# A change to a kernel

A Trainium2 kernel in Tile. Each change is traced through the code before it is run; then its result is given, and at the end why.

## The inputs

The reference program's inputs, by name, type and shape:

~~~text
L0_attn_hidden_states: float32 [2, 1024, 256]
L0_attn_Wq: float32 [2048, 256]
L0_attn_Wk: float32 [512, 256]
L0_attn_Wv: float32 [512, 256]
L0_attn_Wo: float32 [256, 2048]
L0_ffn_gate_w: float32 [64, 256]
L0_ffn_w_gate_up: float32 [64, 352, 256]
L0_ffn_w_down: float32 [64, 256, 176]
L0_ffn_ws_gate_up: float32 [704, 256]
L0_ffn_ws_down: float32 [256, 352]
~~~

## The kernel

This version passes the check below.

~~~python
import math
from contextlib import ExitStack, nullcontext
import concourse.bass as bass
import concourse.tile as tile
from concourse import mybir
from concourse.ap import dram_disjoint_views
from concourse.masks import make_identity
from concourse._compat import with_exitstack
F32 = mybir.dt.float32
F32R = mybir.dt.float32r
BF16 = mybir.dt.bfloat16
I32 = mybir.dt.int32
U32 = mybir.dt.uint32
AF = mybir.ActivationFunctionType
ALU = mybir.AluOpType
AX = mybir.AxisListType
PSUM = bass.MemoryType.PSUM
DRAM = bass.MemoryType.DRAM
B, S, H = 2, 1024, 256
NH, NKV, HD = 16, 4, 128
NG = NH // NKV
P = 128
NT = B * S // P
TPB = S // P
NE, TOPK, FF, SFF = 64, 6, 176, 352
F0, F1 = 112, 64
CAP = 2048
ROW = H + 1 + 2 * TOPK
WROW = 4 * FF + 2 * H
NACC = 3
NLAST = 2
LASTJ = 60
SUMLAG = 5
YR = NT * P + P
NST = 2
OVAT = 32
NTAU = 96
NTHR = (CAP - 2 * P) // P
SCH = ((0, 128), (128, 128), (256, 96))
CH = 256
NCH = S // CH
NEG = -3.0e38
LAG = 2
DOROUTE = True
LASTO = [(0, 7), (1, 6), (2, 5), (3, 4)]
NSH = 2
QORD = (0, 2, 1, 3)
RORD = ((0, 1, 2),)
def merge(tick, *streams):
    tot = [max(sum(c for c, _ in s), 1e-9) for s in streams]
    pos = [0] * len(streams)
    done = [0.0] * len(streams)
    while True:
        best, at = None, None
        for k, s in enumerate(streams):
            if pos[k] < len(s):
                f = (done[k] + 0.5 * s[pos[k]][0]) / tot[k]
                if best is None or f < best:
                    best, at = f, k
        if at is None:
            return
        c, fn = streams[at][pos[at]]
        fn()
        tick()
        done[at] += c
        pos[at] += 1
@with_exitstack
def tile_kernel(ctx, tc, xT, xr, wqkv, wo, rope, gate, wexp, wsgu, wsd, out):
    nc = tc.nc
    pe, dve, act, pool, sp = nc.tensor, nc.vector, nc.scalar, nc.gpsimd, nc.sync
    const = ctx.enter_context(tc.tile_pool(name="const", bufs=1))
    ident = const.tile([P, P], F32, name="ident")
    make_identity(nc, ident)
    accb = const.tile([P, NT, H], F32, name="accb")
    acc = [accb[:, t, :] for t in range(NT)]
    sm = ctx.enter_context(tc.tile_pool(name="sm", bufs=3))
    px = ctx.enter_context(tc.tile_pool(name="px", bufs=2))
    pk = ctx.enter_context(tc.tile_pool(name="pk", bufs=2))
    attn = ctx.enter_context(ExitStack())
    xh = [px.tile([P, 2, S], F32R, tag="xh", name=f"xh{b}") for b in range(B)]
    xl = [px.tile([P, 2, S], F32R, tag="xl", name=f"xl{b}") for b in range(B)]
    pw = attn.enter_context(tc.tile_pool(name="pw", bufs=1))
    mask = pw.tile([P, S], BF16, name="mask")
    dve.memset(mask, 0.0)
    pool.affine_select(
        mask[:, S - P :], mask[:, S - P :], pattern=[[-1, P]], compare_op=ALU.is_ge, fill=NEG,
        base=0, channel_multiplier=1,
    )
    ropet = pw.tile([P, 2, S], F32, name="ropet")
    pq = attn.enter_context(tc.tile_pool(name="pq", bufs=2))
    pr = attn.enter_context(tc.tile_pool(name="pr", bufs=2))
    ppt = attn.enter_context(tc.tile_pool(name="ppt", bufs=3))
    pp = attn.enter_context(tc.tile_pool(name="pp", bufs=11))
    ps_s = attn.enter_context(tc.tile_pool(name="ps_s", bufs=3, space=PSUM))
    ps_t = attn.enter_context(tc.tile_pool(name="ps_t", bufs=2, space=PSUM))
    ps_v = attn.enter_context(tc.tile_pool(name="ps_v", bufs=1, space=PSUM))
    ps_m = attn.enter_context(tc.tile_pool(name="ps_m", bufs=2, space=PSUM))
    def pcopy(out_, in_):
        pool.tensor_scalar(out_, in_, 1.0, 0.0, ALU.mult, ALU.add)
    def split(hi, lo, src, eh, el):
        eh(hi, src)
        el(lo, src, hi.bitcast(F32), ALU.subtract)
    def load_split(src, hi, lo, nm):
        _, a, n = src.shape
        for j in range(a):
            for c in range(0, n, 512):
                e = min(n, c + 512)
                st = pp.tile([P, e - c], F32, tag="p", name=f"st{nm}{j}_{c}")
                sp.dma_start(st, src[:, j, c:e])
                act.copy(hi[:, j, c:e], st)
                dve.tensor_tensor(lo[:, j, c:e], st, hi[:, j, c:e].bitcast(F32), ALU.subtract)
    def load_wkv(g):
        wh = pw.tile([P, 2, 256], F32R, tag="wkh", name=f"wkh{g}")
        wl = pw.tile([P, 2, 256], F32R, tag="wkl", name=f"wkl{g}")
        load_split(wqkv[g][:, :, 512:768], wh, wl, f"wk{g}")
        wv = pw.tile([P, 2, 2, P], F32R, tag="wv", name=f"wv{g}")
        pcopy(wv[:, :, 0, :], wh[:, :, 128:256].bitcast(F32))
        pcopy(wv[:, :, 1, :], wl[:, :, 128:256].bitcast(F32))
        WKV[g] = (wh, wl, wv)
    def load_wq(g):
        wh = pw.tile([P, 2, 512], F32R, tag="wqh", name=f"wqh{g}")
        wl = pw.tile([P, 2, 512], F32R, tag="wql", name=f"wql{g}")
        load_split(wqkv[g][:, :, 0:512], wh, wl, f"wq{g}")
        WQ[g] = (wh, wl)
    def load_wo(g):
        def v(t):
            return t.rearrange("p (a h) o -> p a (h o)", a=2)
        oh = pw.tile([P, NG, H], F32R, tag="oh", name=f"oh{g}")
        ol = pw.tile([P, NG, H], F32R, tag="ol", name=f"ol{g}")
        load_split(v(wo[g]), v(oh), v(ol), f"o{g}")
        WO[g] = (oh, ol)
    def rope_slab(ps, tab, hi, lo, nm, eng=None):
        shp = list(ps.shape)
        eng = eng or pool
        raw = pr.tile(shp, F32, tag="raw", name=f"raw{nm}")
        act.copy(raw, ps)
        rot = pr.tile(shp, F32, tag="rot", name=f"rot{nm}")
        sp.dma_start(rot[0:64], raw[64:128])
        swap[0] = sp.dma_start(rot[64:128], raw[0:64])
        t = pr.tile(shp, F32, tag="t1", name=f"t{nm}")
        eng.tensor_tensor(t, raw, tab(0), ALU.mult)
        eng.tensor_tensor(rot, rot, tab(1), ALU.mult)
        eng.tensor_tensor(t, t, rot, ALU.add)
        def fin():
            (pcopy if steady[0] else act.copy)(hi, t)
            eng.tensor_tensor(lo, t, hi.bitcast(F32), ALU.subtract)
        later(LAG, fin)
    late = []
    swap, steady = [None], [False]
    def later(k, fn):
        late.append([k, fn])
    def tick():
        for e in late:
            e[0] -= 1
        while late and late[0][0] <= 0:
            late.pop(0)[1]()
    def flush():
        while late:
            late.pop(0)[1]()
    WKV, WQ, WO = {}, {}, {}
    KV = {}
    Q = {}
    def proj(ps, w, w0, xs):
        wh, wl = w[0], w[1]
        k = 0
        for hc in range(2):
            for wt, xt in ((wh, 0), (wh, 1), (wl, 0)):
                pe.matmul(ps, wt[:, hc, w0 : w0 + P], xs(xt, hc), start=(k == 0), stop=(k == 5))
                k += 1
    def kv_new(g, b):
        KV[g, b] = (
            pk.tile([P, S], F32R, tag="kh", name=f"kh{g}{b}"),
            pk.tile([P, S], F32R, tag="kl", name=f"kl{g}{b}"),
            pk.tile([P, TPB, P], F32R, tag="vh", name=f"vh{g}{b}"),
            pk.tile([P, TPB, P], F32R, tag="vl", name=f"vl{g}{b}"),
        )
    def k_part(g, b, c, eng=None):
        kh, kl, _, _ = KV[g, b]
        nm = f"k{g}{b}{c}"
        sl = slice(c * 512, (c + 1) * 512)
        ps = ps_m.tile([P, 512], F32, tag="m", name=f"ps{nm}")
        proj(ps, WKV[g], 0, lambda x, hc: (xh, xl)[x][b][:, hc, sl])
        rope_slab(ps, lambda j: ropet[:, j, sl], kh[:, sl], kl[:, sl], nm, eng)
    def v_part(g, b, c):
        _, _, vh, vl = KV[g, b]
        wv = WKV[g][2]
        nm = f"v{g}{b}{c}"
        ps = ps_m.tile([P, 2, 2, P], F32, tag="m", name=f"ps{nm}")
        for t in range(2):
            ts = slice((2 * c + t) * P, (2 * c + t + 1) * P)
            for hc in range(2):
                pe.matmul(ps[:, t], xh[b][:, hc, ts], wv[:, hc], start=(hc == 0), stop=False)
            for hc in range(2):
                pe.matmul(ps[:, t, 0], xl[b][:, hc, ts], wv[:, hc, 0], start=False, stop=(hc == 1))
        t2 = pr.tile([P, 2, P], F32, tag="vt", name=f"t{nm}")
        act.copy(t2, ps[:, :, 1, :])
        dve.tensor_tensor(t2, ps[:, :, 0, :], t2, ALU.add)
        hi, lo = vh[:, 2 * c : 2 * c + 2, :], vl[:, 2 * c : 2 * c + 2, :]
        act.copy(hi, t2)
        dve.tensor_tensor(lo, t2, hi.bitcast(F32), ALU.subtract)
    def q_part(g, b, j, hp, eng=None):
        nm = f"q{g}{b}{j}{hp}"
        if hp == 0:
            Q[g, b, j] = (
                pq.tile([P, NG, 2, P], F32R, tag="qh", name=f"qh{nm}"),
                pq.tile([P, NG, 2, P], F32R, tag="ql", name=f"ql{nm}"),
            )
        qh, ql = Q[g, b, j]
        def two(v):
            return v.rearrange("p (t n) -> p t n", n=P)[:, j : TPB - j : TPB - 1 - 2 * j, :]
        ps = ps_m.tile([P, 2, 2, P], F32, tag="m", name=f"ps{nm}")
        for k in range(2):
            proj(ps[:, k], WQ[g], (2 * hp + k) * P, lambda x, hc: two((xh, xl)[x][b][:, hc, :]))
        hs = slice(2 * hp, 2 * hp + 2)
        rope_slab(
            ps, lambda t: two(ropet[:, t, :]).unsqueeze(1).to_broadcast([P, 2, 2, P]),
            qh[:, hs], ql[:, hs], nm, eng,
        )
    scale = 1.0 / math.sqrt(HD)
    def scores_stream(g, b, i, st):
        kh, kl, _, _ = KV[g, b]
        j0 = min(i, TPB - 1 - i)
        qh, ql = Q[g, b, j0]
        qs = int(i != j0)
        L = (i + 1) * P
        nm = f"{g}{b}{i}"
        cut = 384 if L == 640 else 512
        nhalf = (L + cut - 1) // cut
        st["cut"] = cut
        st["l"] = l = sm.tile([P, nhalf, NG], F32, tag="l", name=f"l{nm}")
        st["p"] = []
        def head(h):
            pt = [pp.tile([P, 512], F32, tag="p", name=f"p{nm}{h}{j}") for j in range(nhalf)]
            st["p"].append(pt)
            mn = sm.tile([P, nhalf], F32, tag="mn", name=f"mn{nm}{h}", bufs=8)
            halves = []
            for j in range(nhalf):
                n = min(cut, L - cut * j)
                ks = slice(cut * j, cut * j + n)
                ps = ps_s.tile([P, 512], F32, tag="s", name=f"s{nm}{h}{j}")
                for k, (qt, kt) in enumerate(((qh, kh), (qh, kl), (ql, kh))):
                    pe.matmul(ps[:, :n], qt[:, h, qs, :], kt[:, ks], start=(k == 0), stop=(k == 2))
                m0 = S - L + cut * j
                dve.tensor_tensor_reduce(
                    ps[:, :n], ps[:, :n], mask[:, m0 : m0 + n], scale=-scale,
                    scalar=3.0e38 if j == 0 else mn[:, j - 1 : j], op0=ALU.add, op1=ALU.min,
                    accum_out=mn[:, j : j + 1],
                )
                halves.append((ps, ks, n))
            for j, (ps, ks, n) in enumerate(halves):
                act.activation(
                    pt[j][:, :n], ps[:, :n], AF.Exp, bias=mn[:, nhalf - 1 : nhalf], scale=-1.0,
                    accum_out=l[:, j, h : h + 1],
                )
        return [(3 * max(L / 2400.0, 0.107), lambda h=h: head(h)) for h in range(NG)]
    def av_stream(g, b, i, st):
        _, _, vh, vl = KV[g, b]
        nm = f"{g}{b}{i}"
        nk = i + 1
        pts = {}
        def trans(kb):
            kc = st["cut"] // P
            tp = ps_t.tile([P, NG, P], F32, tag="t", name=f"tp{nm}{kb}")
            for h in range(NG):
                pe.transpose(tp[:, h, :], st["p"][h][kb // kc][:, kb % kc * P : (kb % kc + 1) * P], ident)
            hi = ppt.tile([P, NG * P], F32R, tag="pth", name=f"pth{nm}{kb}")
            lo = ppt.tile([P, NG * P], F32R, tag="ptl", name=f"ptl{nm}{kb}")
            tf = tp.rearrange("p h q -> p (h q)")
            act.copy(hi, tf)
            dve.tensor_tensor(lo, tf, hi.bitcast(F32), ALU.subtract)
            pts[kb] = (hi, lo)
        def av(kb):
            if kb == 0:
                st["av"] = ps_v.tile([P, NG * P], F32, tag="av", name=f"av{nm}")
            hi, lo = pts.pop(kb)
            for k, (vt, pt) in enumerate(((vh, hi), (vh, lo), (vl, hi))):
                pe.matmul(
                    st["av"], vt[:, kb, :], pt, start=(kb == 0 and k == 0), stop=(kb == nk - 1 and k == 2)
                )
        def norm():
            l = st["l"]
            rl = st["rl"] = sm.tile([P, NG], F32, tag="rl", name=f"rl{nm}")
            if l.shape[1] == 1:
                dve.reciprocal(rl, l[:, 0, :])
            else:
                dve.tensor_tensor(rl, l[:, 0, :], l[:, 1, :], ALU.add)
                dve.reciprocal(rl, rl)
            hi = ppt.tile([P, NG, P], F32R, tag="ath", name=f"ath{nm}", bufs=2)
            lo = ppt.tile([P, NG, P], F32R, tag="atl", name=f"atl{nm}", bufs=2)
            a = st["av"].rearrange("p (h q) -> p h q", h=NG)
            act.copy(hi, a)
            dve.tensor_tensor(lo, a, hi.bitcast(F32), ALU.subtract)
            st["at"] = (hi, lo)
        s = []
        for kb in range(nk + 1):
            if kb < nk:
                s.append((0.44, lambda kb=kb: trans(kb)))
            if kb >= 1:
                s.append((0.65, lambda kb=kb - 1: av(kb)))
        s.append((0.0, norm))
        return s
    def out_stream(g, b, i, st):
        oh, ol = WO[g]
        nm = f"{g}{b}{i}"
        def pair(hp):
            hi, lo = st["at"]
            ps = ps_m.tile([P, 2, H], F32, tag="m", name=f"pso{nm}{hp}")
            a = acc[b * TPB + i]
            for j in range(2):
                h = 2 * hp + j
                for k, (at, ot) in enumerate(((hi, oh), (hi, ol), (lo, oh))):
                    pe.matmul(ps[:, j, :], at[:, h, :], ot[:, h, :], start=(k == 0), stop=(k == 2))
            for j in range(2):
                h = 2 * hp + j
                dve.scalar_tensor_tensor(a, ps[:, j, :], st["rl"][:, h : h + 1], a, ALU.mult, ALU.add)
        return [(0.65, lambda hp=hp: pair(hp)) for hp in range(2)]
    eps = const.tile([P, 1], F32, name="eps")
    dve.memset(eps, 1e-5)
    mhalf = const.tile([P, 1], F32, name="mhalf")
    dve.memset(mhalf, -0.5)
    io_s = const.tile([1, NE], BF16, name="io_s")
    pool.iota(io_s, pattern=[[CAP, NE]], base=0, channel_multiplier=0, allow_small_or_imprecise_dtypes=True)
    lgs = [const.tile([P, NE + 2], F32, name=f"lgs{k}") for k in range(2)]
    m6s = [const.tile([P, 8], F32, name=f"m6s{k}") for k in range(2)]
    for v in (*(v[:, NE:] for v in lgs), *(v[:, TOPK:] for v in m6s)):
        dve.memset(v, NEG)
    tok = const.tile([P, NT + 1], I32, name="tok")
    pool.iota(tok, pattern=[[P, NT + 1]], base=0, channel_multiplier=1)
    io_p = const.tile([NE, 1], F32, name="io_p")
    pool.iota(io_p, pattern=[[1, 1]], base=0, channel_multiplier=1, allow_small_or_imprecise_dtypes=True)
    io_t = const.tile([P, NTAU], F32, name="io_t")
    pool.iota(io_t, pattern=[[1, NTAU]], base=0, channel_multiplier=0, allow_small_or_imprecise_dtypes=True)
    thr = const.tile([P, NTHR], F32, name="thr")
    pool.iota(thr, pattern=[[P, NTHR]], base=2 * P, channel_multiplier=0, allow_small_or_imprecise_dtypes=True)
    row2 = const.tile([P, 1], F32, name="row2")
    pool.iota(row2, pattern=[[1, 1]], base=2 * P, channel_multiplier=1, allow_small_or_imprecise_dtypes=True)
    tri = const.tile([P, P], BF16, name="tri")
    dve.memset(tri, 1.0)
    pool.affine_select(
        tri, tri, pattern=[[1, P]], compare_op=ALU.is_gt, fill=0.0, base=0, channel_multiplier=-1
    )
    ones = const.tile([P, P], BF16, name="ones")
    dve.memset(ones, 1.0)
    cum = const.tile([P, NE], BF16, name="cum")
    dve.memset(cum, 0.0)
    gh = const.tile([P, 2, NE], F32R, name="gh")
    gl = const.tile([P, 2, NE], F32R, name="gl")
    pad = const.tile([P, ROW], F32, name="pad")
    dve.memset(pad, 0.0)
    dve.tensor_copy(pad[:, H : H + 1].bitcast(I32), tok[:, NT : NT + 1])
    dram = ctx.enter_context(tc.tile_pool(name="dram", bufs=1, space=DRAM))
    xg = dram.tile([NE * CAP, ROW], F32, name="xg")
    xgv = dram_disjoint_views(xg, NT * TOPK)
    yd = [dram.tile([YR, H], F32, name=f"yd{k}") for k in range(NACC + NLAST + 1)]
    def init_stream(step):
        r = []
        ne = NE // 16
        def put(dst, src):
            with tc.issue_after(swap[0].ins):
                sp.dma_start(dst, src)
        if step < 16:
            v = xg.rearrange("(e s p) c -> e p s c", s=CAP // P, p=P)
            def rows(e):
                for s_ in range(2):
                    put(v[e, :, s_, :], pad)
            r += [(0.1, lambda e=e: rows(e)) for e in range(step * ne, (step + 1) * ne)]
        elif step < 17 + NACC + NLAST:
            y = yd[step - 16].rearrange("(a p) c -> p a c", p=P)
            n = YR // P
            def zero(a0, a1):
                put(y[:, a0:a1, :], pad[:, 0:H].unsqueeze(1).to_broadcast([P, a1 - a0, H]))
            r += [(0.1, lambda a=a: zero(a, min(n, a + 5))) for a in range(0, n, 5)]
        return r
    def load_x(b, c0, c1):
        load_split(xT[b][:, :, c0:c1], xh[b][:, :, c0:c1], xl[b][:, :, c0:c1], f"x{b}")
    load_wkv(0)
    load_x(0, 0, 512)
    sp.dma_start(ropet[:, :, 0:512], rope[:, :, 0:512])
    load_wq(0)
    load_x(0, 512, 1024)
    sp.dma_start(ropet[:, :, 512:], rope[:, :, 512:])
    gb = [(0, 0), (0, 1), (1, 0), (2, 0), (3, 0), (1, 1), (2, 1), (3, 1)]
    pairs = [[(j, TPB - 1 - j) for j in range(TPB // 2)] for _ in gb]
    pairs[-1] = LASTO
    units = [(g, b, i) for (g, b), pr_ in zip(gb, pairs) for ij in pr_ for i in ij]
    n = len(units)
    def prep(step):
        g, b = gb[step // 4]
        j = step % 4
        r = []
        if step + 1 < n // 2:
            g2, b2 = gb[(step + 1) // 4]
            j2 = min(pairs[(step + 1) // 4][(step + 1) % 4])
            if g2 not in WQ:
                WQ.clear()
                load_wq(g2)
            r += [(1.3, lambda hp=hp: q_part(g2, b2, j2, hp)) for hp in range(2)]
        if step // 4 + 1 < len(gb):
            g3, b3 = gb[step // 4 + 1]
            if j == 0:
                if g3 not in WKV:
                    WKV.clear()
                    load_wkv(g3)
                kv_new(g3, b3)
            if step == 0:
                r += [(1.3, lambda c=c: k_part(g3, b3, c)) for c in range(2)]
                r += [(0.86, lambda c=c: v_part(g3, b3, c)) for c in range(4)]
            elif step > 3:
                r.append((0.86, lambda: v_part(g3, b3, j)))
                if j % 2 == 1:
                    r.append((1.3, lambda: k_part(g3, b3, j // 2)))
        return r
    kv_new(0, 0)
    k_part(0, 0, 0, dve)
    v_part(0, 0, 0)
    q_part(0, 0, 0, 0, dve)
    q_part(0, 0, 0, 1)
    with tc.issue_after(swap[0].ins):
        load_x(1, 0, 1024)
    k_part(0, 0, 1)
    for c in range(1, 4):
        v_part(0, 0, c)
    with tc.issue_after(swap[0].ins):
        for q4 in range(0, NT, 4):
            sp.dma_start(accb[:, q4 : q4 + 4, :], xr[q4 : q4 + 4].rearrange("t p h -> p t h"))
    x1T, tail = {}, {}
    def behind(eng):
        return tc.issue_after(tail[eng].ins) if eng in tail else nullcontext()
    def ln_stats(src, nm):
        st = sm.tile([P, 6], F32, tag="bst", name=f"bst{nm}")
        dve.bn_stats(st, src)
        mv = sm.tile([P, 2], F32, tag="mv", name=f"mv{nm}")
        dve.bn_aggr(mv, st)
        rs = sm.tile([P, 4], F32, tag="rs", name=f"rs{nm}")
        v, y, w, g = (rs[:, k : k + 1] for k in range(4))
        dve.tensor_scalar(v, mv[:, 1:2], 1e-5, None, ALU.add)
        dve.tensor_scalar(g.bitcast(I32), v.bitcast(I32), 1, None, ALU.logical_shift_right)
        dve.tensor_scalar(y.bitcast(I32), g.bitcast(I32), -1.0, float(0x5F3759DF), ALU.mult, ALU.add)
        for _ in range(3):
            dve.scalar_tensor_tensor(w, y, v, y, ALU.mult, ALU.mult)
            dve.tensor_scalar(w, w, -0.5, 1.5, ALU.mult, ALU.add)
            dve.tensor_tensor(y, y, w, ALU.mult)
        return mv, y
    def route_stream(t, last=False):
        st = {}
        b, ti = t // TPB, t % TPB
        ts = slice(ti % 4 * P, (ti % 4 + 1) * P)
        def psum(shp, nm):
            if last:
                return ps_s.tile(shp, F32, tag="s", name=nm)
            return ps_m.tile(shp, F32, tag="m", name=nm)
        def norm():
            mv, rs = ln_stats(acc[t], f"a{t}")
            dve.tensor_scalar(acc[t], acc[t], mv[:, 0:1], rs, ALU.subtract, ALU.mult)
            row = st["row"] = sm.tile([P, ROW], F32, tag="row", name=f"row{t}", bufs=4)
            act.copy(row[:, 0:H], acc[t])
            pool.tensor_copy(row[:, H : H + 1].bitcast(I32), tok[:, t : t + 1])
        def logits():
            if 0 not in x1T:
                t0 = [px.tile([P, 2, S], F32R, tag=tg, name=f"x1{tg}") for tg in ("xh", "xl")]
                for h in range(2):
                    x1T[h] = [v[:, :, h * 512 : (h + 1) * 512] for v in t0]
            if b == 1 and 2 not in x1T:
                for h, tgs in ((2, ("kh", "kl")), (3, ("vh", "vl"))):
                    x1T[h] = [pk.tile([P, 2, 512], F32R, tag=tg, name=f"x1{tg}") for tg in tgs]
            hi, lo = (v[:, :, ts] for v in x1T[t // 4])
            tp = psum([P, 2, P], f"tx{t}")
            for hc in range(2):
                pe.transpose(tp[:, hc, :], acc[t][:, hc * P : (hc + 1) * P], ident)
            act.copy(hi, tp)
            dve.tensor_tensor(lo, tp, hi.bitcast(F32), ALU.subtract)
            st["x"] = hi, lo
        def gates():
            hi, lo = st["x"]
            ps = psum([P, NE], f"lg{t}")
            k = 0
            for hc in range(2):
                for x, g in ((hi, gh), (hi, gl), (lo, gh)):
                    pe.matmul(ps, x[:, hc, :], g[:, hc, :], start=(k == 0), stop=(k == 5))
                    k += 1
            lgp = lgs[t % 2]
            lg = lgp[:, 0:NE]
            act.copy(lg, ps)
            mx = sm.tile([P, 8], F32, tag="mx", name=f"mx{t}")
            dve.max(mx, lg)
            ix = sm.tile([P, 8], U32, tag="ix", name=f"ix{t}")
            dve.max_index(ix, mx, lg)
            dve.tensor_copy(st["row"][:, H + 1 : H + 1 + TOPK], ix[:, 0:TOPK])
            m6 = m6s[t % 2]
            dve.tensor_copy(m6[:, 0:TOPK], mx[:, 0:TOPK])
            mr = sm.tile([P, NE + 2], F32, tag="mr", name=f"mrx{t}", bufs=2)
            dve.match_replace(mr, m6, lgp, -NEG)
            mine = st["mine"] = sm.tile([P, NE], BF16, tag="mine", name=f"minex{t}", bufs=2)
            dve.tensor_scalar(mine, mr[:, 0:NE], -NEG, None, ALU.is_equal)
            nm_ = sm.tile([P, 1], F32, tag="nm", name=f"nm{t}")
            dve.tensor_scalar(nm_, mx[:, 0:1], -1.0, None, ALU.mult)
            ex = sm.tile([P, NE], F32, tag="ex", name=f"exx{t}", bufs=2)
            z = sm.tile([P, 1], F32, tag="z", name=f"z{t}")
            act.activation(ex, lg, AF.Exp, bias=nm_, scale=1.0, accum_out=z)
            e6 = sm.tile([P, TOPK], F32, tag="e6", name=f"e6{t}")
            s6 = sm.tile([P, 1], F32, tag="s6", name=f"s6{t}")
            tail["act"] = act.activation(e6, mx[:, 0:TOPK], AF.Exp, bias=nm_, scale=1.0, accum_out=s6)
            dve.scalar_tensor_tensor(s6, z, 1e-20, s6, ALU.mult, ALU.add)
            dve.reciprocal(s6, s6)
            dve.tensor_scalar(st["row"][:, H + 1 + TOPK :], e6, s6, None, ALU.mult)
        def slots():
            ps = psum([P, NE], f"rk{t}")
            pe.matmul(ps, tri, st["mine"], start=True, stop=False)
            pe.matmul(ps, ones, cum, start=False, stop=False)
            pe.matmul(ps, ones[0:1, :], io_s, start=False, stop=True)
            dve.tensor_tensor(cum, cum, st["mine"], ALU.add)
            at = sm.tile([P, NE], F32, tag="at", name=f"atx{t}", bufs=2)
            dve.tensor_tensor(at, ps, st["mine"], ALU.mult)
            sf = sm.tile([P, 8], F32, tag="sf", name=f"sf{t}")
            dve.max(sf, at)
            si = sm.tile([P, TOPK], I32, tag="si", name=f"si{t}")
            tail["dve"] = dve.tensor_copy(si, sf[:, 0:TOPK])
            for k in range(TOPK):
                pool.indirect_dma_start(
                    out=xgv[t * TOPK + k],
                    out_offset=bass.IndirectOffsetOnAxis(ap=si[:, k : k + 1], axis=0),
                    in_=st["row"], in_offset=None, bounds_check=NE * CAP - 1, oob_is_err=False,
                )
        return [(0.0, norm), (0.22, logits), (0.65, gates), (0.15, slots)]
    def shared_w():
        w = {}
        ws = [px.tile([P, 2, 2 * SFF], F32R, tag=tg, name=f"ws{tg}") for tg in ("xh", "xl")]
        load_split(wsgu, *ws, "ws")
        w["g"] = [v[:, :, 0:SFF] for v in ws]
        w["u"] = [v[:, :, SFF:] for v in ws]
        return w
    flush()
    steady[0] = True
    load_split(gate, gh, gl, "gate")
    sts = [dict() for _ in units]
    routes = []
    for u in range(n + 2):
        streams = []
        if u < n and u % 2 == 0:
            f = prep(u // 2) + init_stream(u // 2)
            h = max(2, (len(f) + 1) // 2)
            fills = (f[:h], f[h:])
        if u < n:
            streams.append(scores_stream(*units[u], sts[u]))
        if 1 <= u <= n:
            streams.append(av_stream(*units[u - 1], sts[u - 1]))
        if u >= 2:
            if units[u - 2][0] not in WO:
                WO.clear()
                load_wo(units[u - 2][0])
            streams.append(out_stream(*units[u - 2], sts[u - 2]))
        if u < n:
            streams.append(fills[u % 2])
        if u >= 3 and units[u - 3][0] == NKV - 1 and DOROUTE:
            routes.append(units[u - 3][1] * TPB + units[u - 3][2])
        if u >= n - 24 and routes and (u % 2 == 0 or u >= n - 8):
            if u < n:
                streams.append(route_stream(routes.pop(0)))
        if u == n - 2:
            sw = shared_w()
        merge(tick, *streams)
    routes.append(units[n - 1][1] * TPB + units[n - 1][2])
    for r in RORD:
        merge(tick, *[route_stream(routes[k], True) for k in r])
    attn.close()
    def pool2(nm, bufs, **k):
        return ctx.enter_context(tc.tile_pool(name=nm, bufs=bufs, reuse_waits="tile", **k))
    praw = pool2("praw", 3)
    pe_s = pool2("pe_s", 3)
    pwt = pool2("pwt", 4)
    pe_x = pool2("pe_x", 4)
    pe_a = pool2("pe_a", 2)
    ps_x = pool2("ps_x", 2, space=PSUM)
    ps_y = pool2("ps_y", 2, space=PSUM)
    ps_a = pool2("ps_a", 2, space=PSUM)
    ps_c = pool2("ps_c", 2, space=PSUM)
    xgr = xg.rearrange("(e s p) c -> e p s c", s=CAP // P, p=P)
    def expert_w(load, nm):
        wt = praw.tile([P, WROW], F32, tag="wt", name=f"wt{nm}")
        load(wt)
        raw = wt[:, 0 : 4 * FF].rearrange("p (c f) -> p c f", c=2)
        rawd = wt[:, 4 * FF :].rearrange("p (c f) -> p c f", c=2)
        uh = pwt.tile([P, 2, 2 * FF], F32R, tag="uh", name=f"uh{nm}")
        ul = pwt.tile([P, 2, 2 * FF], F32R, tag="ul", name=f"ul{nm}")
        with behind("dve"):
            split(uh, ul, raw, pcopy, dve.tensor_tensor)
        dh = pwt.tile([P, 2, H], F32R, tag="dh", name=f"dh{nm}")
        dl = pwt.tile([P, 2, H], F32R, tag="dl", name=f"dl{nm}")
        with behind("dve"):
            split(dh, dl, rawd, act.copy, dve.tensor_tensor)
        return uh, ul, dh, dl
    ny, yk = [0], [0, NACC]
    def expert_load(nm, nt, src, e):
        xs = pe_x.tile([P, 2, ROW], F32, tag="xs", name=f"xs{nm}")
        sp.dma_start(xs[:, 0:nt, :], src)
        return xs, e
    def expert_x(xw, nm, nt):
        xs, e = xw
        n = nt * P
        tp = ps_x.tile([P, 2, 2, P], F32, tag="x", name=f"tx{nm}")
        for j in range(nt):
            for hc in range(2):
                pe.transpose(tp[:, hc, j, :], xs[:, j, hc * P : (hc + 1) * P], ident)
        hi = pe_a.tile([P, 2, 2, P], F32R, tag="xeh", name=f"xeh{nm}")
        lo = pe_a.tile([P, 2, 2, P], F32R, tag="xel", name=f"xel{nm}")
        split(hi[:, :, 0:nt], lo[:, :, 0:nt], tp[:, :, 0:nt], act.copy, dve.tensor_tensor)
        tw = pe_x.tile([P, 2, 2], F32, tag="tw", name=f"tw{nm}", bufs=12)
        junk = pe_x.tile([P, 2, TOPK], F32, tag="wj", name=f"wj{nm}", bufs=4)
        pool.tensor_copy(tw[:, 0:nt, 0].bitcast(I32), xs[:, 0:nt, H].bitcast(I32))
        for j in range(nt):
            dve.scalar_tensor_tensor(
                junk[:, j, :], xs[:, j, H + 1 : H + 1 + TOPK], e, xs[:, j, H + 1 + TOPK :],
                ALU.is_equal, ALU.mult, accum_out=tw[:, j, 1:2],
            )
        if nt == 2:
            hi, lo = (v.rearrange("p c j q -> p c (j q)") for v in (hi, lo))
        else:
            hi, lo = hi[:, :, 0, :], lo[:, :, 0, :]
        return hi, lo, tw
    def expert_up(w, x, nm, nt):
        uh, ul, _, _ = w
        xh_, xl_, _ = x
        n = nt * P
        def chain(ps, c0, c1):
            k = 0
            for hc in range(2):
                for wt, xt in ((uh, xh_), (uh, xl_), (ul, xh_)):
                    pe.matmul(ps, wt[:, hc, c0:c1], xt[:, hc, :], start=(k == 0), stop=(k == 5))
                    k += 1
        pa = ps_a.tile([P, 2, 2 * P], F32, tag="a", name=f"pa{nm}")
        pc = ps_c.tile([P, 2 * P], F32, tag="c", name=f"pc{nm}")
        chain(pa[0:F0, 0, 0:n], 0, F0)
        chain(pa[0:F0, 1, 0:n], F0, 2 * F0)
        chain(pc[:, 0:n], 2 * F0, 2 * FF)
        sg = pe_a.tile([P, 2, 2 * P], F32, tag="sg", name=f"sg{nm}")
        act.activation(sg[0:F0, 0, 0:n], pa[0:F0, 0, 0:n], AF.Silu)
        act.activation(sg[F1:P, 1, 0:n], pc[0:F1, 0:n], AF.Silu)
        a = pe_a.tile([P, 2, 2 * P], F32, tag="a", name=f"a{nm}")
        dve.tensor_tensor(a[0:F0, 0, 0:n], pa[0:F0, 1, 0:n], sg[0:F0, 0, 0:n], ALU.mult)
        dve.tensor_tensor(a[0:F1, 1, 0:n], pc[F1:P, 0:n], sg[F1:P, 1, 0:n], ALU.mult)
        hi = pe_a.tile([P, 2, 2 * P], F32R, tag="ah", name=f"ah{nm}")
        lo = pe_a.tile([P, 2 * P], F32R, tag="al", name=f"al{nm}")
        act.copy(hi[0:F0, 0, 0:n], a[0:F0, 0, 0:n])
        act.copy(hi[0:F1, 1, 0:n], a[0:F1, 1, 0:n])
        dve.tensor_tensor(lo[0:F0, 0:n], a[0:F0, 0, 0:n], hi[0:F0, 0, 0:n].bitcast(F32), ALU.subtract)
        dve.tensor_tensor(
            hi[F1:P, 1, 0:n], a[0:F1, 1, 0:n], hi[0:F1, 1, 0:n].bitcast(F32), ALU.subtract
        )
        return hi, lo
    def expert_down(w, a, tw, nm, nt, yt=None):
        _, _, dh, dl = w
        hi, lo = a
        py = ps_y.tile([P, 2, H], F32, tag="y", name=f"py{nm}")
        for j in range(nt):
            js = slice(j * P, (j + 1) * P)
            f = slice(0, F0)
            pe.matmul(py[:, j, :], hi[f, 0, js], dh[f, 0, :], start=True, stop=False)
            pe.matmul(py[:, j, :], hi[f, 0, js], dl[f, 0, :], start=False, stop=False)
            pe.matmul(py[:, j, :], lo[f, js], dh[f, 0, :], start=False, stop=False)
            pe.matmul(py[:, j, :], hi[0:F1, 1, js], dl[0:F1, 1, :], start=False, stop=False)
            pe.matmul(py[:, j, :], hi[:, 1, js], dh[:, 1, :], start=False, stop=True)
        for j in range(nt):
            y = pe_x.tile([P, H], F32, tag="y", name=f"y{nm}{j}")
            act.activation(y, py[:, j, :], AF.Copy, scale=tw[:, j, 1:2])
            pool.indirect_dma_start(
                out=yt or yd[yk[0] + ny[0] % yk[1]],
                out_offset=bass.IndirectOffsetOnAxis(ap=tw[:, j, 0:1].bitcast(I32), axis=0),
                in_=y, in_offset=None, compute_op=ALU.add,
            )
            ny[0] += 1
    def overflow_table():
        mm = {}
        def psum(nm, shp):
            return ps_y.tile(shp, F32, tag="y", name=f"ov{nm}")
        pc = psum("c", [NE, 1])
        pe.matmul(pc, cum, ones[:, 0:1], start=True, stop=True)
        cc = const.tile([NE, 3], F32, name="ov_cc")
        act.copy(cc[:, 2:3], pc)
        dve.tensor_copy(cc[:, 0:1], io_p)
        gt = const.tile([NE, NTHR], F32, name="ov_gt")
        dve.tensor_scalar(gt, thr[0:NE], cc[:, 2:3], None, ALU.is_lt)
        nf = const.tile([NE, 1], F32, name="ov_nf")
        dve.tensor_reduce(nf, gt, AX.X, ALU.add)
        nb = const.tile([NE, 1], BF16, name="ov_nb")
        dve.tensor_copy(nb, nf)
        p2 = psum("s", [NE, 1])
        pe.matmul(p2, tri[0:NE, 0:NE], nb, start=True, stop=True)
        act.copy(cc[:, 1:2], p2)
        p3 = psum("n", [P, 1])
        pe.matmul(p3, ones[0:NE, :], nb, start=True, stop=True)
        ntot = const.tile([P, 1], I32, name="ov_ntot")
        dve.tensor_copy(ntot, p3)
        en = const.tile([NE, 1], F32, name="ov_en")
        dve.tensor_tensor(en, cc[:, 1:2], nf, ALU.add)
        tmp = pe_s.tile([P, 5, NTAU], F32, tag="sa", bufs=2, name="ov_tmp")
        on = tmp[0:NE, 0, :]
        dve.tensor_scalar(on, io_t[0:NE], cc[:, 1:2], None, ALU.is_ge)
        dve.scalar_tensor_tensor(on, io_t[0:NE], en, on, ALU.is_lt, ALU.mult)
        pv = psum("v", [P, 3, NTAU])
        for j in range(3):
            pe.matmul(pv[:, j, :], cc[:, j : j + 1].to_broadcast([NE, P]), on, start=True, stop=True)
        tv = tmp[:, 1:4, :]
        act.copy(tv, pv)
        ei = const.tile([P, NTAU], I32, name="ov_ei")
        dve.tensor_copy(ei, tv[:, 0, :])
        ef = const.tile([P, NTAU], F32, name="ov_ef")
        dve.tensor_copy(ef, tv[:, 0, :])
        r = tmp[:, 4, :]
        dve.scalar_tensor_tensor(r, tv[:, 1, :], -1.0, io_t, ALU.mult, ALU.add)
        rt = const.tile([P, NTAU], I32, name="ov_rt")
        dve.scalar_tensor_tensor(tv[:, 1, :], tv[:, 0, :], float(CAP // P), r, ALU.mult, ALU.add)
        dve.tensor_scalar(tv[:, 1, :], tv[:, 1, :], 2.0, None, ALU.add)
        dve.tensor_copy(rt, tv[:, 1, :])
        dve.tensor_scalar(r, r, float(P), row2, ALU.mult, ALU.add)
        dve.tensor_tensor(tv[:, 2, :], r, tv[:, 2, :], ALU.is_lt)
        dve.scalar_tensor_tensor(r, tv[:, 0, :], float(CAP), r, ALU.mult, ALU.add)
        dve.scalar_tensor_tensor(r, tv[:, 2, :], float(NE * CAP), r, ALU.mult, ALU.add)
        ix = const.tile([P, NTAU], I32, name="ov_ix")
        dve.tensor_copy(ix, r)
        return ei, ef, rt, ix, ntot
    def overflow_w(er, nm):
        def load(wt):
            sp.dma_start(wt, wexp[bass.ds(er, 1)].rearrange("e p f -> (e p) f"))
        return expert_w(load, nm)
    def overflow_load(rr, ix, e, nm):
        pool.indirect_dma_start(
            out=xg, out_offset=bass.IndirectOffsetOnAxis(ap=ix, axis=0), in_=pad, in_offset=None,
            bounds_check=NE * CAP - 1, oob_is_err=False,
        )
        rows = xg.rearrange("(a p) c -> a p c", p=P)[bass.ds(rr, 1)]
        return expert_load(nm, 1, rows.rearrange("a p c -> p a c"), e)
    def shared_wd(w):
        w["d"] = tuple(pe_s.tile([P, 3, H], F32R, tag=tg, name=tg, bufs=1) for tg in ("sdh", "sdl"))
        hi, lo = w["d"]
        for c, (f0, fn) in enumerate(SCH):
            st = pe_s.tile([P, H], F32, tag="sa", bufs=2, name=f"ssd{c}")
            sp.dma_start(st[0:fn], wsd[f0 : f0 + fn])
            split(hi[0:fn, c, :], lo[0:fn, c, :], st[0:fn], act.copy, dve.tensor_tensor)
    def shared_stream(w, t4):
        xs = x1T[t4]
        aa = []
        def up(c):
            f0, fn = SCH[c]
            pss = []
            for nm in "gu":
                wh, wl = w[nm]
                ps = (ps_a if nm == "g" else ps_c).tile(
                    [P, 512], F32, tag="a" if nm == "g" else "c", name=f"ps{nm}{t4}{c}"
                )
                k = 0
                for hc in range(2):
                    for wt, xt in ((wh, 0), (wh, 1), (wl, 0)):
                        pe.matmul(
                            ps[0:fn], wt[:, hc, f0 : f0 + fn], xs[xt][:, hc, :], start=(k == 0), stop=(k == 5)
                        )
                        k += 1
                pss.append(ps)
            a = pe_s.tile([P, 512], F32, tag="sa", bufs=2, name=f"sa{t4}{c}")
            with behind("act"):
                act.activation(a[0:fn], pss[0][0:fn], AF.Silu)
            dve.tensor_tensor(a[0:fn], pss[1][0:fn], a[0:fn], ALU.mult)
            hi = pe_s.tile([P, 512], F32R, tag="sh", name=f"sh{t4}{c}")
            lo = pe_s.tile([P, 512], F32R, tag="sl", name=f"sl{t4}{c}")
            split(hi[0:fn], lo[0:fn], a[0:fn], act.copy, dve.tensor_tensor)
            aa.append((hi, lo))
        def down(j2):
            dh, dl = w["d"]
            py = (ps_x if t4 % 2 == 0 else ps_y).tile(
                [P, 2, H], F32, tag="x" if t4 % 2 == 0 else "y", name=f"psy{t4}{j2}"
            )
            for j in range(2):
                js = slice((2 * j2 + j) * P, (2 * j2 + j + 1) * P)
                k = 0
                for c, (_, fn) in enumerate(SCH):
                    hi, lo = aa[c]
                    for at, dt in ((hi, dh), (hi, dl), (lo, dh)):
                        pe.matmul(py[:, j, :], at[0:fn, js], dt[0:fn, c, :], start=(k == 0), stop=(k == 8))
                        k += 1
            t = t4 * 4 + 2 * j2
            dve.tensor_tensor(accb[:, t : t + 2, :], py, accb[:, t : t + 2, :], ALU.add)
        return [(2.6, lambda c=c: up(c)) for c in range(3)] + [(2.0, lambda j=j: down(j)) for j in range(2)]
    shared_wd(sw)
    for t4 in range(NSH):
        merge(tick, shared_stream(sw, t4))
    tail.pop("act")
    ei, ef, rt, ix, ntot = overflow_table()
    def overflow_stage(e1, r1, i1, f1, nm):
        er = sp.value_load(e1, min_val=0, max_val=NE - 1)
        rr = sp.value_load(r1, min_val=0, max_val=NE * CAP // P - 1)
        return overflow_w(er, nm), overflow_load(rr, i1, f1, nm)
    def add_sums(k, q):
        qs = slice(4 * q, 4 * q + 4)
        pool.dma_start(
            accb[:, qs, :], yd[k].rearrange("(a p) c -> p a c", p=P)[:, qs, :], accum_op=ALU.add
        )
    jobs = [(e, 2) for e in range(NE)]
    for t in range(NST):
        jobs.insert(OVAT + t, (t, 1))
    W_, X_, A_, L_ = {}, {}, {}, {}
    sums = [(k, q) for k in range(NACC) for q in range(4)]
    nj = len(jobs)
    for j in range(nj + 3):
        if j < nj:
            e, nt = jobs[j]
            if nt == 2:
                W_[j] = expert_w(lambda wt: sp.dma_start(wt, wexp[e]), f"e{e}")
                L_[j] = expert_load(f"e{e}", 2, xgr[e, :, 0:2, :], float(e))
            else:
                W_[j], L_[j] = overflow_stage(
                    ei[0:1, e : e + 1], rt[0:1, e : e + 1], ix[:, e : e + 1], ef[:, e : e + 1], f"o{e}"
                )
        if 1 <= j <= nj:
            e, nt = jobs[j - 1]
            X_[j - 1] = expert_x(L_.pop(j - 1), f"x{j-1}", nt)
        if 2 <= j <= nj + 1:
            e, nt = jobs[j - 2]
            A_[j - 2] = expert_up(W_[j - 2], X_[j - 2], f"u{j-2}", nt)
        if j == LASTJ + 3:
            yk[:] = [NACC, NLAST]
        if j >= LASTJ + SUMLAG and sums:
            add_sums(*sums.pop(0))
            add_sums(*sums.pop(0))
        if j >= 3:
            tail.clear()
            e, nt = jobs[j - 3]
            expert_down(W_.pop(j - 3), A_.pop(j - 3), X_.pop(j - 3)[2], f"d{j-3}", nt)
    def finish(q, nm):
        mv = sm.tile([P, 4, 2], F32, tag="mv4", name=f"mv{nm}{q}")
        for k in range(4):
            st = sm.tile([P, 6], F32, tag="bst", name=f"bst{nm}{q}{k}")
            dve.bn_stats(st, acc[4 * q + k])
            dve.bn_aggr(mv[:, k, :], st)
        rs = sm.tile([P, 4], F32, tag="rs4", name=f"rs{nm}{q}")
        pool.tensor_tensor(rs, mv[:, :, 1], eps.to_broadcast([P, 4]), ALU.add)
        pool.tensor_tensor(rs, rs, mhalf.to_broadcast([P, 4]), ALU.pow)
        nb = sm.tile([P, 4], F32, tag="nb4", name=f"nb{nm}{q}")
        dve.scalar_tensor_tensor(nb, mv[:, :, 0], -1.0, rs, ALU.mult, ALU.mult)
        for k in range(4):
            o = pe_x.tile([P, H], F32, tag="y", name=f"o{nm}{q}{k}")
            if k % 2 == 0:
                act.activation(o, acc[4 * q + k], AF.Identity, scale=rs[:, k : k + 1], bias=nb[:, k : k + 1])
            else:
                dve.tensor_scalar(o, acc[4 * q + k], mv[:, k, 0:1], rs[:, k : k + 1], ALU.subtract, ALU.mult)
            sp.dma_start(out[4 * q + k], o)
    for k, q in sums:
        add_sums(k, q)
    for q in QORD:
        for k in range(NLAST):
            add_sums(NACC + k, q)
    if NSH < 3:
        merge(tick, shared_stream(sw, 2))
    merge(tick, shared_stream(sw, 3))
    for q in QORD:
        finish(q, "b")
    nov = nc.values_load(ntot[0:1, 0:1], min_val=0, max_val=NTAU)
    with tc.If(nov > NST):
        with tc.For_i(NST, nov, 1) as i:
            e1 = sm.tile([P, 2], I32, tag="ove", name="ov_e1")
            dve.tensor_copy(e1[:, 0:1], ei[:, bass.ds(i, 1)])
            dve.tensor_copy(e1[:, 1:2], rt[:, bass.ds(i, 1)])
            i1 = sm.tile([P, 1], I32, tag="ovi", name="ov_i1")
            dve.tensor_copy(i1, ix[:, bass.ds(i, 1)])
            f1 = sm.tile([P, 1], F32, tag="ovf", name="ov_f1")
            dve.tensor_copy(f1, ef[:, bass.ds(i, 1)])
            w, xs = overflow_stage(e1[0:1, 0:1], e1[0:1, 1:2], i1, f1, "ol")
            x = expert_x(xs, "ol", 1)
            a = expert_up(w, x, "ol", 1)
            expert_down(w, a, x[2], "ol", 1, yd[NACC + NLAST])
        for q in range(4):
            add_sums(NACC + NLAST, q)
            finish(q, "c")
def layouts(inputs):
    import numpy as np
    a = {k: np.asarray(v) for k, v in inputs.items()}
    x = a["L0_attn_hidden_states"]
    r = {}
    r["xT"] = np.ascontiguousarray(x.reshape(B, S, 2, P).transpose(0, 3, 2, 1))
    r["xr"] = np.ascontiguousarray(x.reshape(NT, P, H))
    wq = a["L0_attn_Wq"].reshape(NKV, 512, 2, P).transpose(0, 3, 2, 1)
    wk = a["L0_attn_Wk"].reshape(NKV, 128, 2, P).transpose(0, 3, 2, 1)
    wv = a["L0_attn_Wv"].reshape(NKV, 128, 2, P).transpose(0, 3, 2, 1)
    r["wqkv"] = np.ascontiguousarray(np.concatenate([wq, wk, wv], axis=3))
    r["wo"] = np.ascontiguousarray(a["L0_attn_Wo"].reshape(H, NKV, NG, P).transpose(1, 3, 2, 0))
    inv = 1.0 / 10000.0 ** (np.arange(0, HD, 2, dtype=np.float32) / HD)
    f = np.arange(S, dtype=np.float32)[None, :] * inv.astype(np.float32)[:, None]
    cs, sn = np.cos(f), np.sin(f)
    r["rope"] = np.ascontiguousarray(
        np.stack([np.concatenate([cs, cs]), np.concatenate([-sn, sn])], axis=1)
    ).astype(np.float32)
    r["gate"] = np.ascontiguousarray(a["L0_ffn_gate_w"].reshape(NE, 2, P).transpose(2, 1, 0))
    w = a["L0_ffn_w_gate_up"].reshape(NE, 2 * FF, 2, P).transpose(0, 3, 2, 1)
    w = [w[..., 0:F0], w[..., FF : FF + F0], w[..., F0:FF], w[..., FF + F0 : 2 * FF]]
    w = np.concatenate(w, axis=3).reshape(NE, P, 4 * FF)
    d = a["L0_ffn_w_down"].transpose(0, 2, 1)
    d = [np.pad(d[:, 0:F0], ((0, 0), (0, P - F0), (0, 0))), np.concatenate([d[:, F0:], d[:, F0:]], axis=1)]
    r["wexp"] = np.ascontiguousarray(np.concatenate([w] + d, axis=2))
    r["wsgu"] = np.ascontiguousarray(a["L0_ffn_ws_gate_up"].reshape(2 * SFF, 2, P).transpose(2, 1, 0))
    r["wsd"] = np.ascontiguousarray(a["L0_ffn_ws_down"].T)
    return r
def kernel(**inputs):
    import concourse.bacc as _bacc
    import numpy as _np
    from concourse.bass_utils import run_bass_kernel_spmd as _run
    nc = _bacc.Bacc("TRN2", target_bir_lowering=False, num_devices=1)
    arrays, args = {}, []
    for name, a in layouts(inputs).items():
        arrays[f"in_{name}_dram"] = a
        args.append(
            nc.dram_tensor(f"in_{name}_dram", a.shape, mybir.dt.from_np(a.dtype), kind="ExternalInput").ap()
        )
    args.append(nc.dram_tensor("out_0_dram", (NT, P, H), F32, kind="ExternalOutput").ap())
    with tile.TileContext(nc, schedule_with_timeline_sim=True) as tc:
        tile_kernel(tc, *args)
    r = _run(nc, [arrays], core_ids=[0])
    return _np.asarray(r.results[0]["out_0_dram"]).reshape(B, S, H)
~~~

## The check

Each version is built for the chip and then run in the instruction-level simulator with its race detector on. The run must end, and the outputs must be finite and agree with the reference within bounds. A version can fail by a data race, a semaphore race, a deadlock, NaN or inf, wrong values, a read of memory that it has not written, or a refusal by the build. The simulator fills memory that was never written with NaN and refuses most reads of bytes that still belong to an earlier tile. Tile gives a tile its slot at its first write; tiles of one tag take their slots in the order in which the code first writes them, while other ready work may be reordered; a deadlock over slots is found when the kernel is built. The race detector takes semaphore waits and drains, with what follows from them, as order. Queue order serves between TensorE's matmuls and transposes, except in the row-tile case below; on another engine it does not order a compute instruction's write after an earlier compute instruction's read, whatever the distance. It also counts as data races, when nothing orders them, two engines on one PSUM bank and 32-partition quadrant, reads included; two matmuls from different row tiles of one tiling mode into one bank and quadrant; and two Pool instructions in which different Q7 cores both read or both write the same 16 partitions, the cores being counted from each operand's start partition. A wait on an engine's compute instruction covers its earlier compute instructions. Most reads of SBUF or PSUM bytes last written under another tensor's name are refused, padding included.

## Change 1, to the kernel above

~~~diff
--- before.py
+++ after.py
@@ -27,11 +27,11 @@
 CAP = 2048
 ROW = H + 1 + 2 * TOPK
 WROW = 4 * FF + 2 * H
-NACC = 3
-NLAST = 2
+NACC = 2
+NLAST = 1
 LASTJ = 60
 SUMLAG = 5
-YR = NT * P + P
+YR = NT * P + 2 * P
 NST = 2
 OVAT = 32
 NTAU = 96
@@ -324,8 +324,8 @@
     m6s = [const.tile([P, 8], F32, name=f"m6s{k}") for k in range(2)]
     for v in (*(v[:, NE:] for v in lgs), *(v[:, TOPK:] for v in m6s)):
         dve.memset(v, NEG)
-    tok = const.tile([P, NT + 1], I32, name="tok")
-    pool.iota(tok, pattern=[[P, NT + 1]], base=0, channel_multiplier=1)
+    tok = const.tile([P, NT + 2], I32, name="tok")
+    pool.iota(tok, pattern=[[P, NT + 2]], base=0, channel_multiplier=1)
     io_p = const.tile([NE, 1], F32, name="io_p")
     pool.iota(io_p, pattern=[[1, 1]], base=0, channel_multiplier=1, allow_small_or_imprecise_dtypes=True)
     io_t = const.tile([P, NTAU], F32, name="io_t")
@@ -345,9 +345,9 @@
     dve.memset(cum, 0.0)
     gh = const.tile([P, 2, NE], F32R, name="gh")
     gl = const.tile([P, 2, NE], F32R, name="gl")
-    pad = const.tile([P, ROW], F32, name="pad")
+    pad = const.tile([P, 2, ROW], F32, name="pad")
     dve.memset(pad, 0.0)
-    dve.tensor_copy(pad[:, H : H + 1].bitcast(I32), tok[:, NT : NT + 1])
+    dve.tensor_copy(pad[:, :, H].bitcast(I32), tok[:, NT : NT + 2])
     dram = ctx.enter_context(tc.tile_pool(name="dram", bufs=1, space=DRAM))
     xg = dram.tile([NE * CAP, ROW], F32, name="xg")
     xgv = dram_disjoint_views(xg, NT * TOPK)
@@ -362,13 +362,13 @@
             v = xg.rearrange("(e s p) c -> e p s c", s=CAP // P, p=P)
             def rows(e):
                 for s_ in range(2):
-                    put(v[e, :, s_, :], pad)
+                    put(v[e, :, s_, :], pad[:, s_, :])
             r += [(0.1, lambda e=e: rows(e)) for e in range(step * ne, (step + 1) * ne)]
         elif step < 17 + NACC + NLAST:
             y = yd[step - 16].rearrange("(a p) c -> p a c", p=P)
             n = YR // P
             def zero(a0, a1):
-                put(y[:, a0:a1, :], pad[:, 0:H].unsqueeze(1).to_broadcast([P, a1 - a0, H]))
+                put(y[:, a0:a1, :], pad[:, 0, 0:H].unsqueeze(1).to_broadcast([P, a1 - a0, H]))
             r += [(0.1, lambda a=a: zero(a, min(n, a + 5))) for a in range(0, n, 5)]
         return r
     def load_x(b, c0, c1):
@@ -659,15 +659,18 @@
             pe.matmul(py[:, j, :], lo[f, js], dh[f, 0, :], start=False, stop=False)
             pe.matmul(py[:, j, :], hi[0:F1, 1, js], dl[0:F1, 1, :], start=False, stop=False)
             pe.matmul(py[:, j, :], hi[:, 1, js], dh[:, 1, :], start=False, stop=True)
+        if yt is None:
+            yt = yd[yk[0] + ny[0] % yk[1]]
+            ny[0] += 1
+        yv = dram_disjoint_views(yt, 2) if nt == 2 else [yt]
         for j in range(nt):
             y = pe_x.tile([P, H], F32, tag="y", name=f"y{nm}{j}")
             act.activation(y, py[:, j, :], AF.Copy, scale=tw[:, j, 1:2])
             pool.indirect_dma_start(
-                out=yt or yd[yk[0] + ny[0] % yk[1]],
+                out=yv[j],
                 out_offset=bass.IndirectOffsetOnAxis(ap=tw[:, j, 0:1].bitcast(I32), axis=0),
                 in_=y, in_offset=None, compute_op=ALU.add,
             )
-            ny[0] += 1
     def overflow_table():
         mm = {}
         def psum(nm, shp):
@@ -724,7 +727,7 @@
         return expert_w(load, nm)
     def overflow_load(rr, ix, e, nm):
         pool.indirect_dma_start(
-            out=xg, out_offset=bass.IndirectOffsetOnAxis(ap=ix, axis=0), in_=pad, in_offset=None,
+            out=xg, out_offset=bass.IndirectOffsetOnAxis(ap=ix, axis=0), in_=pad[:, 0, :], in_offset=None,
             bounds_check=NE * CAP - 1, oob_is_err=False,
         )
         rows = xg.rearrange("(a p) c -> a p c", p=P)[bass.ds(rr, 1)]
@@ -844,12 +847,12 @@
             sp.dma_start(out[4 * q + k], o)
     for k, q in sums:
         add_sums(k, q)
+    if NSH < 3:
+        merge(tick, shared_stream(sw, 2))
+    merge(tick, shared_stream(sw, 3))
     for q in QORD:
         for k in range(NLAST):
             add_sums(NACC + k, q)
-    if NSH < 3:
-        merge(tick, shared_stream(sw, 2))
-    merge(tick, shared_stream(sw, 3))
     for q in QORD:
         finish(q, "b")
     nov = nc.values_load(ntot[0:1, 0:1], min_val=0, max_val=NTAU)
~~~

### Trace

1. Hunks in order.
- Constants: `NACC` 3→2, `NLAST` 2→1, so `yd` holds 4 tensors instead of 6; `YR` 2176→2304 rows.
- `tok` widens to `[P, 18]`.
- `pad` becomes `[P, 2, ROW]`, with row ids from `tok[:, 16:18]`.
- `rows(e)` writes `pad[:, s_, :]`; `zero` reads `pad[:, 0, 0:H]`.
- `expert_down`: one `yt` per job, `ny` counts jobs, and both scatters of a two-tile job go through `dram_disjoint_views(yt, 2)`.
- `overflow_load` reads `pad[:, 0, :]`.
- Tail: the last `add_sums` calls move behind the shared streams 2 and 3.

2. `tok` and `pad`. The iota gives `tok[p, c] = p + 128c`: column 16 holds 2048..2175 and column 17 holds 2176..2303, both below `YR` = 2304. `dve.memset(pad, 0.0)` covers all 2×269 columns. `pad[:, :, H].bitcast(I32)` is `[128, 2]` with a step of 269 four-byte elements inside one partition row of 538, so it is aligned and never leaves the partition. The same form already appears as `xs[:, 0:nt, H].bitcast(I32)`. The copy is int32 to int32 on VectorE, and values below 2^24 would survive even an fp32 path exactly. All bytes of `pad` are written under its name before `put` reads them.

3. Zeroing of `yd`. `n // 2` = 32 steps. `step < 17 + 2 + 1` = 20 gives steps 16..19, hence `yd[0]`..`yd[3]`, matching `range(NACC + NLAST + 1)` = 4. With `n = 2304 // 128` = 18 the calls are `zero(0,5)`, `(5,10)`, `(10,15)`, `(15,18)`: every block is covered, including the new block 17. The source `pad[:, 0, 0:H]` stops before the id column and is all zeros.

4. Are the two scatters of one job really disjoint? The Trainium skill, "DMA: Bandwidth & Descriptors", states that an accumulating DMA reads its destination and writes it later, so that an overlapping write in between is lost. The views declare the two scatters independent, so the rows must differ.
- Real rows: a token has one slot per expert, since `at = ps * mine` with rank from `tri` and `cum`. It sits in at most one of slot blocks 0 and 1 of expert e, never both.
- Pad rows in block 0, partition p, carry id 2048+p; in block 1 they carry 2176+p. These ranges do not meet, and real ids are below 2048.
- With an average of 2048·6/64 = 192 tokens per expert, an expert with 192 tokens has block 1 partitions 64..127 padded with 2240..2303. An expert with 100 tokens has block 0 padded with 2148..2175 and block 1 with 2176..2303. No row is shared.
Within one DMA the ids are unique per partition, as that page demands for scatters. `put(v[e, :, s_, :], pad[:, s_, :])` closes the question.

5. One corner of `slots`: for expert 0, rank 0, `at` is 0, tied with the unselected columns, and `dve.max` still returns 0 as the sixth value, which is the right slot. This puts the token in block 0 only, so step 4 stands.

6. Do jobs that share a `yd[k]` stay ordered? `nj` = 66. `expert_down` of job j−3 runs at loop index j. With `yk = [0, 2]`, job 0 uses `yd[0]`, job 1 `yd[1]`, job 2 `yd[0]`, job 31 `yd[1]`, the overflow jobs 32 and 33 `yd[0]` and `yd[1]` through `[yt]`, and job 59 `yd[1]`. At j = 63, `yk` becomes `[2, 1]` before the down of job 60, so jobs 60..65 all use `yd[2 + ny % 1]` = `yd[2]`. A token picks six experts, so different jobs do accumulate into the same real rows, and the two-tile jobs that have padding share pad rows. View 1 of job 61 must therefore follow both views of job 60.

7. The body of `dram_disjoint_views` is not printed, and the Trainium skill does not say how views from separate calls relate. What the printed lines show: each job makes its own call, and independence is requested only among the views that one call returns. The other use gives evidence for the link to the parent: the scatters through `xgv` follow the `put` writes through plain `xg` and precede the plain reads `xgr[e, :, 0:2, :]`, with no manual edge, so view accesses are ordered against the parent tensor. That covers `zero` before the scatters, `[yt]` in jobs 32 and 33, and `add_sums` reading `yd[k]`. Views from two different calls on one tensor are a new pairing, for which the printed lines request no exemption. This remains the main uncertainty and is not shown to fail.

8. `sums`. It now has 2×4 = 8 entries. The loop runs j = 0..68; `j >= 65` pops two each at j = 65, 66, 67, 68, eight in all. `sums` is non-empty with an even count at each test, so the second `pop` never fails, and the later `for k, q in sums` is empty. The last writers of `yd[0]` and `yd[1]` are jobs 58 and 59, traced at j = 61 and 62, before the first read at j = 65. No later job writes those tensors.

9. Overflow. `overflow_load` scatters `pad[:, 0, :]`, shape `[128, 269]`, contiguous per partition, ids 2048+p. These jobs have `nt` = 1, one scatter with unique ids. If fewer than two overflow tiles exist, `on` is zero in that column, so `rt` = t + 2, the count is 0 and all 128 rows are padded: block 2 or 3 of expert 0, never blocks 0 or 1, whose ids step 4 relies on. In the loop, `yt = yd[3]` is passed, `yt is None` is false, and `add_sums(3, q)` reads the zeroed or accumulated tensor.

10. Tail order. `accb` now receives the VectorE adds of `down` for t4 = 2, 3 first, then `add_sums(2, q)` for q in `QORD`, then `finish`. Each is an access to the tracked tile `accb`, with the accumulating DMA traced after the adds and before `bn_stats`. Every contribution is added once: `yd[0]`, `yd[1]` in the loop, `yd[2]` here. Only fp32 summation order changes. `add_sums` takes no pool slot; `shared_stream` uses tags `a`, `c`, `x`, `y`, `sa`, `sh`, `sl` in the same relative order, and the `y` tiles of `pe_x` are released by scatters, and in `finish` by the output stores, that wait only on work traced before them, so no cycle forms.

11. Space. `pad` grows by 269×4 = 1076 bytes and `tok` by 4 bytes per partition. The full total is not formed here, and the growth is about 1 KiB. PSUM is untouched.

12. Weighing. No fault is certain. The riskiest new access is the pair of accumulating scatters through `yv[0]` and `yv[1]`, closed by the separate pad ids from `tok[:, NT : NT + 2]` and the larger `YR`. The possible faults, in order of meeting, are a lack of SBUF space at build, then unordered scatters from separate view calls on one `yd`, which would be a data race. Neither follows from the printed lines, so the version is expected to pass.

Verdict before the run: it passes the check (chance of passing: 70 in 100).

### Result

The version failed with a data race.

~~~text
RaceCondition: Single-core race (core 0)
READ(yd0_149) without proper synchronization with prior op WRITE(yd0_149) that updates DMASW1_49 to 208, but this READ only waited on DMASW1_49 >= 192. Both are SDMA packets (numbered per (queue, engine) ring, over the whole run, in the order their producers registered them): prior is packet #97 on SWDGE queue 0 (qPoolDynamic) engine 0; current is packet #100 on SWDGE queue 0 (qPoolDynamic) engine 15: different SDMA engines of one queue, and nothing but a waited semaphore orders packets across engines. Remedy: wait the earlier DMA's semaphore before issuing the later one, or keep every packet  [cut]
Prior Instruction I-12879 :  PL DMACopy wait:S[Activation_49]>=1055 out=[dt.float32@yd0_149_set:[[256, 2304], [1, 256]]] in=[dt.float32@yd01_12875_set:[[256, 128], [1, 256]], dt.int32@twx0_12738_set+2:[[4, 128], [1, 1]], R[Pool_last_index_12877]] queue=qPoolDynamic mode=Copy oob_is_err=True cce_op=AluOpType.add single_packet=False ant_dge_precooked=False  update:S[DMASW1_49]+=16
Current Instruction I-13032 :  PL DMACopy wait:S[Activation_49]>=1070 out=[dt.float32@yd0_149_set:[[256, 2304], [1, 256]]] in=[dt.float32@yd20_13028_set:[[256, 128], [1, 256]], dt.int32@twx2_12822_set:[[4, 128], [1, 1]], R[Pool_last_index_13030]] queue=qPoolDynamic mode=Copy oob_is_err=True cce_op=AluOpType.add single_packet=False ant_dge_precooked=False  update:S[DMASW4_49]+=16
~~~

## Trying a fix

The message sets a READ of `yd0_149` by I-13032, whose source is `yd20` (job 2, j = 0), against the WRITE by I-12879 from `yd01` (job 0, j = 1). The write brings DMASW1_49 to 208; the read waited only for 192. With `yk` = [0, 2] both jobs use `yd[0]`, and tokens shared by experts 0 and 2 meet in one row. The new line `yv = dram_disjoint_views(yt, 2) if nt == 2 else [yt]` makes a call per job, and view 1 of one job and view 0 of a later job evidently receive no mutual order here. The remedy is cut. A repair must order each job's pair after both earlier scatters. An access through the plain parent does so, as `put` and `xgr` around `xgv` show; plain `yt` for both scatters would give up the independent pair. `xgv` gives each scatter its own view, used once and for slots of its own, and needs nothing.

~~~diff
--- before.py
+++ after.py
@@ -663,4 +663,6 @@
             yt = yd[yk[0] + ny[0] % yk[1]]
             ny[0] += 1
+        if nt == 2:
+            pool.dma_start(yt[YR - 1 : YR, :], pad[0:1, 0, 0:H])
         yv = dram_disjoint_views(yt, 2) if nt == 2 else [yt]
         for j in range(nt):
~~~

The plain write to row 2303 overlaps the declared range of every view, so it should wait for both scatters of the earlier job, and both new views should wait for it. That row is padding and `add_sums` stops at row 2047, so values stay. No tile slot or SBUF byte is added; at most 64 small DMAs join the Pool queue. The open risks are that view tracking treats a partial parent write differently after scatters, or that another fault was hidden. Chance of passing: 72 in 100.

The patched version passed the check.

The run bears out that the plain write to row 2303 orders successive pairs on one `yd` (the patched version was not run on a chip). That is a cure: two scatters of one job stay independent. It costs 64 small DMAs on the Pool queue, one per two-tile job, where later Pool work may wait behind them; the first on each `yd` orders no earlier pair. That tracking takes a partial parent write after view scatters as order was a guess at left-out lines, which the pass supports.

## Why change 1 failed

The deciding rule comes from the first run's message: Tile put no wait between view 1 of one job and view 0 of a later job on the same `yd`, where the views came from separate calls of `dram_disjoint_views(yt, 2)`. The message shows this pair only; whether Tile orders views of the same number from separate calls is not printed. The disjointness holds only inside a job: a token can sit in block 1 of expert 0 and block 0 of expert 2. The kernel before the change scattered into the plain `yd[...]`, where Tile ordered the writes.

A chip could lose an addition where such a token exists and the two scatters are in flight together: the Trainium skill, "DMA: Bandwidth & Descriptors", states that an overlapping accumulate in flight loses an addition (not run on a chip). That page also says that the same engine or queue does not order a DMA behind an earlier one's write.

The trace in hindsight. Step 6 stated the need: "View 1 of job 61 must therefore follow both views of job 60". Step 7 then found no line that supplies it, called it the main uncertainty and still let it go: "independence is requested only among the views that one call returns". That assumed that views from separate calls are ordered against each other, on evidence from `xgv` that concerns views against the parent only. The patched version relies on just that evidence, and passes. Step 12 did list scatters from separate view calls as a possible data race, but ranked the within-job pair as riskiest and expected a pass.

The printed code showed the new pairing, though not how Tile treats it: `xgv[t * TOPK + k]` gives each of 96 scatters its own view, used once, whereas `yv[j]` places views 0 and 1 on one `yd` job after job with changing rows, and the change removed the plain `out=yt or yd[...]` that had ordered them.

The reported pair has pad ids 2176..2303 and 2048..2175, so in that pair only real tokens can collide. The SBUF shortage named in step 12 occurred neither in the failing nor in the patched version.

To carry over. When accumulating scatters move from a plain DRAM tensor to `dram_disjoint_views` and later jobs reuse that tensor, test every view of one job against every view of each later job on that tensor. If their data-dependent rows can meet, find the line that makes the later DMA wait on the earlier one.
